# A change to a kernel

A Trainium2 kernel in raw Bass. Each change is traced through the code before it is run; then its result is given, and at the end why.

## The inputs

From the reference program:

~~~python
kernel_name = 'mk_macaron_d1_jaxref_r4_38c966'
~~~

The reference program's inputs, by name, type and shape:

~~~text
L0_attn_x: float32 [4, 512, 512]
L0_attn_w_in: float32 [2560, 512]
L0_attn_w_out: float32 [512, 512]
L0_ffn_switch_w: float32 [8, 262144]
L0_ffn_switch_b: float32 [8]
L0_ffn_w1: float32 [8, 32, 32]
L0_ffn_b1: float32 [8, 32]
L0_ffn_w2: float32 [8, 32, 32]
L0_ffn_b2: float32 [8, 32]
L0_ffn_w3: float32 [512, 512]
L0_ffn_b3: float32 [512]
~~~

## The kernel

This version passes the check below. Parts that the changes do not touch are left out, as marked.

~~~python
from contextlib import ExitStack
import concourse.bass as bass
from concourse import mybir
P = 128
ALU = mybir.AluOpType
ACT = mybir.ActivationFunctionType
AX = mybir.AxisListType
F32 = mybir.dt.float32
F32R = mybir.dt.float32r
BF16 = mybir.dt.bfloat16
B, S, D = 4, 512, 512
NT = S // P
KC = D // P
E, TOPK = 8, 2
HD = 32
HPC = P // HD
CHUNK = 64
ROLES = 4
GUARD = 1e-6
LN_EPS = 1e-5
RMS_EPS = 1.1920928955078125e-07
A_MIN, A_MAX = 0.6, 0.9995
LEAST = 1.2e-38
FB = HD + 1
RT = 4
RC = HD // RT
TABLES = D + 2 * FB * E + 2 * E
PAIR = 2
HALF = PAIR * HD
WIN_PARTS = 1 + KC
PART = KC * D
JOB_A, JOB_V, JOB_K, JOB_G = range(ROLES)
OUT_JOBS = ROLES * KC
IN_JOBS = NT + OUT_JOBS
HEADS = D // HD
H_JOBS = TOPK * KC
HID = 2
class Steps:
    def __init__(self, eng, sem):
        self.eng, self.sem, self.base, self.n = eng, sem, 0, 0
    def mark(self, ins):
        self.n += 1
        ins.then_inc(self.sem, 1)
        return self.base + self.n
    def wait(self, value):
        self.eng.wait_ge(self.sem, value)
    def do(self, ins):
        self.wait(self.mark(ins))
def macaron_kernel(nc, x, w_in, w_out, switch_w, tables_in, w3, out):
    x2_dram = nc.dram_tensor("x2_dram", (B, S, D), F32).ap()
    with ExitStack() as ctx:
        def sb(name, shape, dt=F32, into=ctx):
            return into.enter_context(nc.sbuf_tensor(name, shape, dt))
        def sem(name):
            return ctx.enter_context(nc.semaphore(name))
# ... lines 56 to 106 left out
        with ExitStack() as region:
            sb("xn_pad", [P, 2 * KC * S + KC * S // 2], into=region)
            xn_h = sb("xn_h", [P, NT * D], into=region)
            xn_z = sb("xn_z", [P, NT * D], into=region)
        xt_hi = sb("xt_hi", [P, KC, S], F32R)
        xt_lo = sb("xt_lo", [P, KC, S], F32R)
        hf = sb("hf", [P, TOPK, S])
        h_hi = sb("h_hi", [P, TOPK, S], F32R)
        h_lo = sb("h_lo", [P, TOPK, S], F32R)
        z_hi = sb("z_hi", [P, KC, S], F32R)
        with ExitStack() as region:
            raw_y = sb("raw_y", [P, 2, PART], into=region)
        with ExitStack() as region:
            prod_late = sb("prod_late", [P, TOPK, FB, E], into=region)
            w_diag_late = sb("w_diag_late", [P, TOPK, PAIR, HD], into=region)
            set1 = [sb("w1_sel1", [P, TOPK, HD], into=region), sb("w2_sel1", [P, FB], into=region),
                    sb("w1_hi1", [P, P], F32R, into=region), sb("w1_lo1", [P, P], F32R, into=region),
                    sb("w2_hi1", [P, 3, HALF], F32R, into=region), sb("w2_lo1", [P, 3, HALF], F32R, into=region)]
        y_hi = sb("y_hi", [P, KC, S], F32R)
        y_lo = sb("y_lo", [P, KC, S], F32R)
        with ExitStack() as region:
            raw_x = sb("raw_x", [P, PART], into=region)
        x1p = sb("x1p", [P, NT, D])
        with ExitStack() as region:
            xn_0 = sb("xn_0", [P, NT * D], into=region)
        with ExitStack() as region:
            hf_row = sb("hf_row", [P, TOPK, S], into=region)
        decay = sb("decay", [P, S])
        q_sq = [sb(f"q_sq{i}", [P, S]) for i in range(2)]
        yt = sb("yt", [P, S])
        with ExitStack() as region:
            raw_q = sb("raw_q", [P, PART], into=region)
        qn = sb("qn", [P, NT, D])
        ident_r = sb("ident_r", [P, P], F32R)
        ident = ident_r[:].bitcast(F32)
        ones = sb("ones", [P, P])
        heads = sb("heads", [P, HD])
        head_of = heads[:, 0:HPC]
        diag = sb("diag", [P, RC])
        row_part = sb("row_part", [P, RT, B])
        row_of = sb("row_of", [P, B])
        tables = sb("tables", [P, TABLES])
        b3_half = tables[:, 0:D]
        tab = [tables[:, D + k * FB * E:D + (k + 1) * FB * E].rearrange("p (f e) -> p f e", e=E) for k in range(2)]
        b2_tab = tables[:, D + 2 * FB * E:D + 2 * FB * E + E]
        sw_bias = tables[:, D + 2 * FB * E + E:TABLES]
        pair_of = sb("pair_of", [P, PAIR])
        set0 = [sb("w1_sel0", [P, TOPK, HD]), sb("w2_sel0", [P, FB]),
                sb("w1_hi0", [P, P], F32R), sb("w1_lo0", [P, P], F32R),
                sb("w2_hi0", [P, 3, HALF], F32R), sb("w2_lo0", [P, 3, HALF], F32R)]
        stats = sb("stats", [P, NT, 6])
        mv = sb("mv", [P, B, NT, 2])
        rstd = sb("rstd", [P, B, NT])
        neg_mu = sb("neg_mu", [P, B, NT])
        shift = sb("shift", [P, B, NT])
        mv1 = sb("mv1", [P, NT, 2])
        rstd1 = sb("rstd1", [P, NT])
        neg_half = sb("neg_half", [P, HEADS])
        ms = sb("ms", [P, NT, HEADS])
        rs = sb("rs", [P, NT, HEADS])
        two = sb("two", [P, 1])
        table_out = sb("table_out", [P, 1])
        part = sb("part", [P, E])
        lmix = sb("lmix", [P, B, E])
        lg = sb("lg", [P, B, E])
        probs = sb("probs", [P, B, E])
        eq = sb("eq", [P, B, E])
# ... lines 174 to 181 left out
        b2_row = sb("b2_row", [P, 1])
        def weights(of):
            return dict(sel=of[0:2], w1_hi=of[2], w1_lo=of[3], w2_hi=of[4], w2_lo=of[5])
        ffn0 = dict(weights(set0), z_hi=z_hi, z_lo=z_lo, xt_hi=xt_hi,
                    xt_lo=xt_lo, prod=prod, w_diag=w_diag)
        late0 = dict(ffn0, prod=prod_late, w_diag=w_diag_late)
        late1 = dict(weights(set1), z_hi=z_hi1, z_lo=z_lo1, xt_hi=xt_hi1,
                     xt_lo=xt_lo1, prod=prod_late, w_diag=w_diag_late)
        hid0 = (hf, h_hi, h_lo)
        hid1 = (hf1, h_hi1, h_lo1)
        hid_row = (hf_row, h_hi_row, h_lo_row)
        first_chunk = [xa, x1p, x_chunk2, x_chunk3]
        def is_late(f):
            return isinstance(f, int) and f >= B
        def ffn_set(f):
            return (late1 if f % 2 else late0) if is_late(f) else ffn0
        def ffn_input(f):
            if isinstance(f, int) and f > B:
                return ((xa1, s_xa1, 16), (x1p, s_xa2, 16), (xa, s_xa, 16 * (B + 1)))[f - B - 1]
            if isinstance(f, int) and f == 0:
                return xa, s_x0, NT - 1
            return xa, s_xa, 16 * f
        def late_copy(b, t):
            return t >= NT - 2 and not is_first(b)
        def is_first(f):
            return isinstance(f, int) and f == 0
        def hid_set(f, c):
            if c % 2 == 0:
                return hid0
            return hid1 if is_first(f) or is_late(f) else hid_row
        banks = [ctx.enter_context(nc.psum_tensor(f"bank{i}", [P, 512], F32)) for i in range(8)]
        in_bank = banks[0:4]
        t_bank = banks[4:6]
        o_bank = banks[6:8]
        x_bank = t_bank + in_bank[2:4]
        h_bank = in_bank[0:2]
        q_bank = t_bank + in_bank[0:2]
        raw = [raw_q[:], raw_y[:, 0, :], raw_y[:, 1, :], raw_x[:], raw_y[:, 1, :]]
        part_hi = [wq_hi[:].rearrange("p k n -> p (k n)")]
        part_hi += [win_hi[:, c].rearrange("p r k n -> p (r k n)") for c in range(KC)]
        part_lo = [wq_lo[:].rearrange("p k n -> p (k n)")]
        part_lo += [win_lo[:, c].rearrange("p r k n -> p (r k n)") for c in range(KC)]
        s_small = sem("s_small")
        s_b3l = sem("s_b3l")
        s_xr = [sem(f"s_xr{i}") for i in range(2)]
        s_xc = [sem(f"s_xc{t}") for t in range(NT)]
        s_x0 = sem("s_x0")
        SW_PARTS = [1, 1, 4, 4]
        s_sw = [[sem(f"s_sw{t}_{i}") for i in range(parts)] for t, parts in enumerate(SW_PARTS)]
        s_swl = sem("s_swl")
        s_xa = sem("s_xa")
        s_xa1 = sem("s_xa1")
        s_xa2 = sem("s_xa2")
        s_w3r = sem("s_w3r")
        s_wor = sem("s_wor")
        s_raw = [sem(f"s_raw{i}") for i in range(WIN_PARTS)]
        s_x2 = sem("s_x2")
        s_out = [sem(f"s_out{t}") for t in range(NT)]
        s_pc = sem("s_pc")
        s_b3 = sem("s_b3")
        s_w3h = sem("s_w3h")
        s_woh = sem("s_woh")
        s_whi = sem("s_whi")
        s_wlo = sem("s_wlo")
        s_w3l = sem("s_w3l")
        s_wol = sem("s_wol")
        s_rv = sem("s_rv")
        s_rp = sem("s_rp")
        s_rn = sem("s_rn")
        s_rs2 = sem("s_rs2")
        s_rna = sem("s_rna")
# ... lines 253 to 293 left out
        FIRST = ["O0", "O1", "O2", "O3", "W0", "W1", "W2", "W3"]
        ROW = ["A0", "A1", "O0", "O1", "O2", "A2", "O3", "W0", "W1", "W2", "W3", "A3"]
        ROW_OUT = ["A0", "A1", "A2", "W0", "W1", "W2", "W3", "A3"]
# ... lines 297 to 299 left out
        def out_bank(name):
            return x_bank[int(name[1])] if name[0] == "O" else o_bank[int(name[1]) % 2]
        def row_bank(name):
            return x_bank[int(name[1])] if name[0] == "O" else o_bank[ROW_OUT.index(name) % 2]
        last_bank = o_bank + t_bank
        def job_first(name):
            return FIRST.index(name)
        def job_row(b, name):
            return b * len(ROW) + (row_base + ROW.index(name))
        def job_last(name):
            return last_base + int(name[1])
        def b2_of(f):
            if isinstance(f, int):
                return b2_col[:, f % B:f % B + 1]
            return b2_row[:]
        def job_ffn(f, name):
            if is_late(f):
                return job_late(f, name)
            return job_first(name) if isinstance(f, int) and f == 0 else job_row(f - 1, name)
        def job_late(f, name):
            n, r = int(name[1]), f - B
            if name[0] == "O":
                return late_base + (n if r == 0 else KC + 8 * (r - 1) + 2 * n + 1)
            return late_base + KC + (8 * r + 2 * n if r < B - 1 else 8 * (B - 1) + n)
        EVENTS = [(0, t, 0, B) for t in range(NT)]
        EVENTS += [(1, t, 0, B - 1) for t in range(NT)]
        EVENTS += [(1, t, B - 1, B) for t in range(NT)]
        FEW, LAST = NT, 2 * NT
        xn_of = [[xnw, xnr, xnw, xnr], [xnw, xnr, xn_h, xn_z]]
        def normed(n):
            _, t, lo, hi = EVENTS[n]
            if n < FEW + 2:
                return n + 1
            assert n >= LAST
            return n - 1
        LATE_PIECES = []
        for i in range(WIN_PARTS):
            LATE_PIECES.append((NT + ROLES * i, [(8 * i, 8 * i + 8), (40 + 4 * i, 44 + 4 * i)]))
        def mm3(pe, res, a_hi, a_lo, b_hi, b_lo, start, stop, onto=False):
            pe.matmul(res, a_hi, b_hi, start=start, stop=False, skip_group_check=onto)
            pe.matmul(res, a_hi, b_lo, start=False, stop=False, skip_group_check=onto)
            return pe.matmul(res, a_lo, b_hi, start=False, stop=stop, skip_group_check=onto)
        block = ctx.enter_context(nc.Block())
        @block.sync
        def _(sp):
            def row_of(src, f):
                return src[f].rearrange("(t p) d -> p t d", p=P)
            def chunk_load(src, t, rows):
                dst = xa if t % 2 == 0 else x1p
                sp.dma_start(dst[:, 0:rows], src[0:rows, t * P:(t + 1) * P, :].rearrange("b p d -> p b d")
                             ).then_inc(s_xr[t % 2], 16)
            def first_load(t):
                sp.dma_start(first_chunk[t][:], x[:, t * P:(t + 1) * P, :].rearrange("b p d -> p b d")
                             ).then_inc(s_xc[t], 16)
            def weight_load(t):
                n = E * D // SW_PARTS[t]
                src = switch_w[:, t].rearrange("p d e c -> p (d e c)")
                dst = route_w[:, t].rearrange("p d e c -> p (d e c)")
                for i in range(SW_PARTS[t]):
                    sp.dma_start(dst[:, i * n:(i + 1) * n], src[:, i * n:(i + 1) * n]).then_inc(s_sw[t][i], 16)
            first_load(0)
            for t in range(NT - 1):
                first_load(t + 1)
                weight_load(t)
            sp.dma_start(b3_half, tables_in[:, 0:D]).then_inc(s_b3l, 16)
            weight_load(NT - 1)
            sp.dma_start(tables[:, D:TABLES], tables_in[:, D:TABLES]).then_inc(s_small, 16)
            sp.wait_ge(s_x0, 2)
            sp.wait_ge(s_rn, normed(2))
            sp.wait_ge(s_sw[NT - 1][1], 16)
            sp.dma_start(w3_raw[:], w3).then_inc(s_w3r, 16)
            for i in range(WIN_PARTS - 1):
                sp.dma_start(raw[i], w_in[i]).then_inc(s_raw[i], 16)
            sp.wait_ge(s_x0, 3)
            sp.wait_ge(s_rn, normed(3))
            sp.dma_start(wo_raw[:], w_out).then_inc(s_wor, 16)
            sp.wait_ge(s_wlo, 3)
            sp.dma_start(raw[KC], w_in[KC]).then_inc(s_raw[KC], 16)
            def store_x2(b, t, src, job):
                sp.wait_ge(s_obf, job + 1)
                sp.dma_start(x2_dram[b, t * P:(t + 1) * P, :], src[:, t, :]).then_inc(s_x2, 16)
            with sp.Fori(0, B - 1) as b:
                sp.wait_ge(s_obf, b * len(ROW) + row_base)
                sp.dma_start(xa[:], row_of(x, b + 1)).then_inc(s_xa, 16)
                for t in range(NT):
                    store_x2(b, t, x1p, job_row(b, f"A{t}"))
            sp.wait_ge(s_x2, 16 * NT * (B - 1))
            sp.wait_ge(s_obf, last_base)
            chunk_load(x2_dram, 0, B - 1)
            chunk_load(x2_dram, 1, B - 1)
            def late_weights(i):
                jobs, spans = LATE_PIECES[i]
                sp.wait_ge(s_in, IN_JOBS * (B - 1) + jobs)
                for g in spans:
                    late_piece(*g)
            def late_piece(lo, hi):
                cols = slice(lo * E * HD, hi * E * HD)
                sp.dma_start(route_w[:].rearrange("p t d e c -> p (t d e c)")[:, cols],
                             switch_w.rearrange("p t d e c -> p (t d e c)")[:, cols]).then_inc(s_swl, 16)
            late_weights(0)
            late_weights(1)
            sp.wait_ge(s_rn, normed(FEW))
            chunk_load(x2_dram, 2, B - 1)
            late_weights(2)
            sp.wait_ge(s_rn, normed(FEW + 1))
            chunk_load(x2_dram, 3, B - 1)
            late_weights(3)
            sp.wait_ge(s_rna, 1)
            sp.dma_start(xa[:], row_of(x2_dram, 0)).then_inc(s_xa, 16)
            late_weights(4)
            sp.wait_ge(s_y, KC * B)
# ... lines 411 to 428 left out
        def _(pe):
            def route(phase):
                if phase == 1:
                    pe.wait_ge(s_obf, last_base + 1)
                    pe.wait_ge(s_swl, 16 * (2 * WIN_PARTS + 1))
                for t in range(NT):
                    if phase == 0 and t == NT - 1:
# ... lines 436 to 453 left out
            def logits(phase):
                if phase == 1:
                    pe.wait_ge(s_obf, last_base + 2)
                pe.wait_ge(s_mix, phase + 1)
                pe.matmul(o_bank[1][:, 0:B * E], ones[:], lmix[:].rearrange("p b e -> p (b e)"),
                          start=True, stop=True).then_inc(s_lg, 1)
            def t1(f, c, after_row, after_ffn):
                if c == 0:
                    pe.wait_ge(s_xn, NT * (f + 1))
                if after_ffn:
                    pe.wait_ge(s_obf, job_late(f - 1, f"O{c}") + 1)
                elif after_row is not None:
                    if c < 2:
                        pe.wait_ge(s_qm, KC * after_row + KC - 1 + c)
# ... lines 468 to 480 left out
            def hidden(f, c, after_row):
# ... lines 482 to 486 left out
                for k in range(PAIR):
                    if after_row is not None and c == 0:
                        pe.wait_ge(s_ina, OUT_JOBS * after_row + 15 + k)
                    elif not (isinstance(f, int) and f == 0 and c == 0):
                        pe.wait_ge(s_gelu, H_JOBS * f + PAIR * (c - 1) + k + 1)
                half = [slice(k * HALF, (k + 1) * HALF) for k in range(PAIR)]
# ... lines 493 to 500 left out
            def experts_out(f, c):
                use = ffn_set(f)
                if c == 0:
                    pe.wait_ge(s_sel[1], f + 1)
                _, hi, lo = hid_set(f, c)
                for k in range(PAIR):
                    pe.wait_ge(s_hl, H_JOBS * f + PAIR * c + k + 1)
                    out_cols = slice(HALF, 3 * HALF) if k == 0 else slice(0, 2 * HALF)
                    mm = mm3(pe, x_bank[c][:], use["w2_hi"][:].rearrange("p j c -> p (j c)")[:, out_cols],
                             use["w2_lo"][:].rearrange("p j c -> p (j c)")[:, out_cols], hi[:, k, :],
                             lo[:, k, :], False, k == PAIR - 1, True)
                mm.then_inc(s_ob, 1)
            def project(t, bank, a_hi, a_lo, w_hi, w_lo, chunks=range(KC), chunk_wait=lambda k: None):
                tok = slice(t * P, (t + 1) * P)
                for k in chunks:
                    chunk_wait(k)
                    mm = mm3(pe, bank[:], a_hi[:, k, tok], a_lo[:, k, tok], w_hi[:, k, :], w_lo[:, k, :],
                             k == 0, k == KC - 1)
                if chunks[-1] == KC - 1:
                    mm.then_inc(s_ob, 1)
            def w3_tile(f, t, bank, free):
                use = ffn_set(f)
                def z_ready(k):
                    if t == 0:
                        pe.wait_ge(s_obf, job_ffn(f, f"O{k}") + 1)
                if free is not None:
                    pe.wait_ge(s_obf, free + 1)
                project(t, bank, use["z_hi"], use["z_lo"], w3_hi, w3_lo, chunk_wait=z_ready)
            def w3_ahead():
                pe.wait_ge(s_w3h, 1)
                pe.wait_ge(s_w3l, 1)
                bank = out_bank("W0")
                for k in range(KC - 1):
                    pe.wait_ge(s_zh, k + 1)
                    pe.matmul(bank[:], z_hi[:, k, 0:P], w3_hi[:, k, :], start=(k == 0), stop=False)
                    pe.matmul(bank[:], z_hi[:, k, 0:P], w3_lo[:, k, :], start=False, stop=False)
            def w3_behind():
                bank = out_bank("W0")
                for k in range(KC - 1):
                    pe.wait_ge(s_obf, job_first(f"O{k}") + 1)
                    pe.matmul(bank[:], z_lo[:, k, 0:P], w3_hi[:, k, :], start=False, stop=False)
                k = KC - 1
                pe.wait_ge(s_zh, KC)
                pe.matmul(bank[:], z_hi[:, k, 0:P], w3_hi[:, k, :], start=False, stop=False)
                pe.matmul(bank[:], z_hi[:, k, 0:P], w3_lo[:, k, :], start=False, stop=False)
                pe.wait_ge(s_obf, job_first(f"O{k}") + 1)
                pe.matmul(bank[:], z_lo[:, k, 0:P], w3_hi[:, k, :], start=False, stop=True).then_inc(s_ob, 1)
            def w3_late(f, t):
                free = job_late(f, f"W{t - 2}") if t >= 2 else job_late(f - 1, f"W{t + 2}") if f > B else None
                w3_tile(f, t, out_bank(f"W{t}"), free)
            def out_tile(b, t, bank, chunks=range(KC)):
                if t == 0:
                    pe.wait_ge(s_yh, KC * b + chunks[-1] + 1)
                    pe.wait_ge(s_yl, KC * b + chunks[-1] + 1)
                project(t, bank, y_hi, y_lo, wo_hi, wo_lo, chunks)
            def t2(b, t):
                if t == 0:
                    pe.wait_ge(s_gelu, H_JOBS * (b + 1))
                pe.wait_ge(s_xn1, NT * b + t + 1)
                for c in range(KC):
                    tp = pe.transpose(in_bank[t][:, c * P:(c + 1) * P],
                                      xnw[:, t * D + c * P:t * D + (c + 1) * P], ident[:])
                tp.then_inc(s_t2, 1)
            def q_tile(b, t, first):
                bank, tok = q_bank[t], slice(t * P, (t + 1) * P)
                if first and t == 0:
                    pe.wait_ge(s_whi, 1)
                pe.wait_ge(s_t2h, NT * b + t + 1)
# ... lines 569 to 571 left out
                for k in range(KC):
                    pe.matmul(bank[:], xl[:, k, tok], wq_hi[:, k, :], start=False, stop=False)
                if first and t == 0:
                    pe.wait_ge(s_wlo, 1)
                pe.wait_ge(s_t2a, NT * b + t + 1)
                for k in range(KC):
                    mm = pe.matmul(bank[:], xbf[:, k, tok], wq_lo[:, k, :], start=False, stop=(k == KC - 1))
                mm.then_inc(s_in, 1)
            def q_back(b, c):
                pe.wait_ge(s_qn, NT * (b + 1))
                if c >= 2:
                    pe.wait_ge(s_qm, KC * b + c - 1)
                for t in range(NT):
                    mm = pe.transpose(t_bank[c % 2][:, t * P:(t + 1) * P], qn[:, t, c * P:(c + 1) * P], ident[:])
                mm.then_inc(s_qt, 1)
            def in_part(b, first):
                for t in range(NT):
                    q_tile(b, t, first)
                    if first and t < 2:
                        t2(b, t + 2)
                for c in range(KC):
                    if first:
                        pe.wait_ge(s_whi, c + 2)
                        pe.wait_ge(s_wlo, c + 2)
                    for r in range(ROLES):
                        bank = in_bank[(r + 2) % 4]
# ... lines 598 to 612 left out
                def do(name, chunks=range(KC)):
                    n, bank = int(name[1]), row_bank(name)
                    if name[0] == "O":
                        experts_out(f, n)
                        return
                    i = ROW_OUT.index(name)
                    free = job_row(b, ROW_OUT[i - 2]) if i >= 2 else job_row(b, ROW[0]) - 1
                    if name[0] == "W":
                        w3_tile(f, n, bank, free)
                    else:
                        if chunks[0] == 0:
                            pe.wait_ge(s_obf, free + 1)
                        if isinstance(b, int) and b == 0 and name == "A0":
                            pe.wait_ge(s_woh, 1)
                            pe.wait_ge(s_wol, 1)
                        out_tile(b, n, bank, chunks)
# ... lines 629 to 709 left out
        def _(act):
            def load_table(func):
                act.activation(table_out[:], two[:], func)
            def route_exp(phase):
                act.wait_ge(s_sh, phase + 1)
                act.activation(probs[:], lg[:], ACT.Exp).then_inc(s_exp, 1)
            def t1_out(f, c):
                use = ffn_set(f)
                act.wait_ge(s_t1, KC * f + c + 1)
                act.activation(use["xt_hi"][:, c, :], x_bank[c][:], ACT.Copy).then_inc(s_t1e, 1)
            def gelu(f, c):
                if c == 0:
                    act.wait_ge(s_b1, f + 1)
                for k in range(TOPK):
                    act.wait_ge(s_h, H_JOBS * f + TOPK * c + k + 1)
                    if not (is_first(f) and c < 2):
                        act.wait_ge(s_hl, H_JOBS * f + TOPK * (c - HID) + k + 1)
                    act.activation(hid_set(f, c)[0][:, k, :], h_bank[k][:], ACT.Gelu,
                                   bias=ffn_set(f)["sel"][1][:, HD:FB]).then_inc(s_gelu, 1)
            def hidden_hi(f, c, read_job):
                src, hi, _ = hid_set(f, c)
                if read_job is not None:
                    act.wait_ge(s_ob, read_job + 1)
                for k in range(TOPK):
                    act.wait_ge(s_gelu, H_JOBS * f + TOPK * c + k + 1)
                    act.activation(hi[:, k, :], src[:, k, :], ACT.Copy).then_inc(s_hh, 1)
            def second_hi(f, c):
                src, hi, _ = hid_set(f, c)
                if c == 0:
                    act.wait_ge(s_sel[1], f + 1)
                elif c >= HID:
                    act.wait_ge(s_ob, job_ffn(f, f"O{c - HID}") + 1)
                act.wait_ge(s_gelu, H_JOBS * f + TOPK * c + TOPK)
                act.activation(hi[:, 1, :], src[:, 1, :], ACT.Copy).then_inc(s_hh, 1)
            def z_out(f, c):
                act.wait_ge(s_ob, job_ffn(f, f"O{c}") + 1)
                use = ffn_set(f)
                act.activation(use["z_hi"][:, c, :], x_bank[c][:], ACT.Identity,
                               bias=b2_of(f)).then_inc(s_zh, 1)
            def ffn(f, begun):
                t1_out(f, 0)
                load_table(ACT.Gelu)
                t1_out(f, 1)
                begun()
                t1_out(f, 2)
                gelu(f, 0)
                second_hi(f, 0)
                t1_out(f, 3)
                gelu(f, 1)
                second_hi(f, 1)
                for c in range(KC):
                    z_out(f, c)
                    if c < 2:
                        gelu(f, c + 2)
                        second_hi(f, c + 2)
            def t2_out(b):
                for t in range(NT):
                    act.wait_ge(s_t2, NT * b + t + 1)
                    src = in_bank[t][:].rearrange("p (c s) -> p c s", c=KC)
                    cols = slice(t * P, (t + 1) * P)
                    act.activation(xh[:, :, cols], src, ACT.Copy).then_inc(s_t2h, 1)
                    if late_copy(b, t):
                        continue
                    act.activation(xbf[:, :, cols], src, ACT.Copy).then_inc(s_t2a, 1)
                for t in range(NT):
                    if late_copy(b, t):
                        act.wait_ge(s_t2v, NT * b + t + 1)
                        cols = slice(t * P, (t + 1) * P)
                        act.activation(xbf[:, :, cols], in_bank[t][:].rearrange("p (c s) -> p c s", c=KC),
                                       ACT.Copy).then_inc(s_t2a, 1)
            def y_out(b, c):
                act.wait_ge(s_y, KC * b + c + 1)
                act.activation(y_hi[:, c, :], yt[:], ACT.Copy).then_inc(s_yh, 1)
            def group(b, c):
                def bank(r):
                    act.wait_ge(s_in, IN_JOBS * b + NT + ROLES * c + r + 1)
                    return in_bank[(r + 2) % 4][:]
                if c >= 1:
                    y_out(b, c - 1)
                src = bank(JOB_A)
                act.activation(decay[:], src, ACT.Sigmoid, bias=two[:]).then_inc(s_ina, 1)
                src = bank(JOB_V)
                act.activation(vt[:], src, ACT.Copy).then_inc(s_ina, 1)
                src = bank(JOB_K)
                act.activation(kt[:], src, ACT.Tanh).then_inc(s_ina, 1)
                src = bank(JOB_G)
                act.activation(gt[:], src, ACT.Sigmoid).then_inc(s_ina, 1)
            def q_square(b, t):
                act.wait_ge(s_in, IN_JOBS * b + t + 1)
                if t >= 2:
                    act.wait_ge(s_qr, NT * b + t - 1)
                act.activation(q_sq[t % 2][:], q_bank[t][:], ACT.Square).then_inc(s_sq, 1)
            def attention(b, between=lambda c: None):
                for t in range(NT):
                    q_square(b, t)
                for c in range(KC):
                    group(b, c)
                    between(c)
            def row_ffn(b):
                def begun():
                    y_out(b, KC - 1)
                ffn(b + 1, begun)
                t2_out(b + 1)
                load_table(ACT.Sigmoid)
            def split_in(g):
                act.wait_ge(s_raw[g], 16)
                act.activation(part_hi[g], raw[g], ACT.Copy).then_inc(s_whi, 1)
            def first_ffn():
                for c in range(KC):
                    t1_out(0, c)
                act.wait_ge(s_w3r, 16)
                act.activation(w3_hi[:], w3_raw[:], ACT.Copy, scale=0.5).then_inc(s_w3h, 1)
                route_exp(0)
                load_table(ACT.Gelu)
                gelu(0, 0)
                second_hi(0, 0)
                gelu(0, 1)
                second_hi(0, 1)
                for c in range(KC):
                    if c == KC - 1:
                        split_in(0)
                    z_out(0, c)
                    if c < 2:
                        gelu(0, c + 2)
                        second_hi(0, c + 2)
            for t in range(1, NT):
                act.wait_ge(s_xc[t], 16)
                if t == 1:
                    act.wait_ge(s_rn, normed(0))
                act.activation(xa[:, t, :], first_chunk[t][:, 0, :], ACT.Copy).then_inc(s_x0, 1)
            act.wait_ge(s_b3l, 16)
            act.activation(b3_half, b3_half, ACT.Copy, scale=0.5).then_inc(s_b3, 1)
            act.wait_ge(s_pc, 1)
            first_ffn()
            split_in(1)
            split_in(2)
            t2_out(0)
            load_table(ACT.Sigmoid)
            split_in(3)
            def weights(c):
                if c == 0:
                    split_in(4)
                if c == 1:
                    act.wait_ge(s_wor, 16)
                    act.activation(wo_hi[:], wo_raw[:], ACT.Copy).then_inc(s_woh, 1)
            attention(0, weights)
            row_ffn(0)
            with act.Fori(1, B - 1) as b:
                attention(b)
                row_ffn(b)
            def route_norm(t):
                act.wait_ge(s_rs2, t + 1)
                for b in range(B - 1):
                    dst = xn_of[1][t][:].rearrange("p (d b c) -> p d b c", b=B, c=RC)[:, :, b, :]
                    src = (xa if t % 2 == 0 else x1p)[:, b, :].rearrange("p (d c) -> p d c", c=RC)
                    ins = act.activation(dst, src, ACT.Identity, scale=rstd[:, b, t:t + 1], bias=shift[:, b, t:t + 1])
                ins.then_inc(s_rna, 1)
            def row_norm(f, row, dst):
                src, *loaded = ffn_input(f)
                if f == B:
                    act.wait_ge(s_yl, KC * B)
                else:
                    act.wait_ge(s_rm, 2 * NT)
                act.wait_ge(*loaded)
                for t in range(NT):
                    act.activation(dst[:, t * D:(t + 1) * D], src[:, t, :], ACT.Identity,
                                   scale=rstd[:, row, t:t + 1], bias=shift[:, row, t:t + 1]).then_inc(s_xn, 1)
            attention(B - 1, lambda c: route_norm(c) if c == 2 else None)
            y_out(B - 1, KC - 1)
            route_norm(NT - 1)
            row_norm(B, 0, xn_0)
            load_table(ACT.Exp)
            for c in range(KC):
                t1_out(B, c)
            route_exp(1)
            load_table(ACT.Gelu)
            for c in range(2):
                gelu(B, c)
                hidden_hi(B, c, None)
# ... lines 889 to 933 left out
            def route_rstd(n):
                _, t, lo, hi = EVENTS[n]
                pool.wait_ge(s_rv, n + 1)
                pool.tensor_tensor(rstd[:, lo:hi, t], mv[:, lo:hi, t, 1], neg_half[:, 0:hi - lo],
                                   ALU.pow).then_inc(s_rp, 1)
                if FEW <= n < LAST:
                    pool.wait_ge(s_rp, n + 1)
                    pool.tensor_tensor(shift[:, lo:hi, t], neg_mu[:, lo:hi, t], rstd[:, lo:hi, t],
                                       ALU.mult).then_inc(s_rs2, 1)
            def residual_bias(f, t):
                ap = ffn_input(f)[0][:, t, :]
                pool.wait_ge(s_xn, NT * f + t + 1)
                pool.tensor_tensor(ap, ap, b3_half, ALU.add).then_inc(s_xb, 1)
            def ln_rstd(b):
                for t in range(NT):
                    pool.wait_ge(s_v1, NT * b + t + 1)
                    pool.tensor_tensor(rstd1[:, t:t + 1], mv1[:, t, 1:2], neg_half[:, 0:1],
                                       ALU.pow).then_inc(s_p1, 1)
            def q_rstd(b, t):
                pool.wait_ge(s_ms, NT * b + t + 1)
                pool.tensor_tensor(rs[:, t, :], ms[:, t, :], neg_half[:], ALU.pow).then_inc(s_rs, 1)
# ... lines 955 to 988 left out
        def _(ve):
            own = Steps(ve, s_ve)
            def route_src(n):
                phase, t, lo, hi = EVENTS[n]
                slot = first_chunk[t] if phase == 0 else (xa if t % 2 == 0 else x1p)
                return lambda b: x1[:, t, :] if lo > 0 else slot[:, b, :]
            def route_stats(n):
                phase, t, lo, hi = EVENTS[n]
                src = route_src(n)
                if lo == 0:
                    if phase == 0:
                        ve.wait_ge(s_xc[t], 16)
                    else:
                        ve.wait_ge(s_xr[t % 2], 16 * (t // 2 + 1))
                for b in range(lo, hi):
                    m = own.mark(ve.bn_stats(stats[:, b, :], src(b)))
                return m
            def route_var(n, m):
                phase, t, lo, hi = EVENTS[n]
                own.wait(m)
                for b in range(lo, hi):
                    m = own.mark(ve.bn_aggr(mv[:, b, t, :], stats[:, b, :]))
                own.wait(m)
                if FEW <= n < LAST:
                    ve.tensor_scalar(neg_mu[:, lo:hi, t], mv[:, lo:hi, t, 0], -1.0, None, ALU.mult)
                ve.tensor_scalar(mv[:, lo:hi, t, 1], mv[:, lo:hi, t, 1], LN_EPS, None, ALU.add).then_inc(s_rv, 1)
# ... lines 1015 to 1029 left out
                def over_e(ap):
                    return ap.unsqueeze(2).to_broadcast([P, B, E])
# ... lines 1032 to 1052 left out
            def gate(phase):
# ... lines 1054 to 1066 left out
                own.wait(m)
            def select(row, f, n, gates=lambda: None):
                use = ffn_set(f)
                w_diag = use["w_diag"]
# ... lines 1071 to 1087 left out
                else:
# ... lines 1089 to 1102 left out
                    hi, lo = use["w2_hi"][:, 1, :], use["w2_lo"][:, 1, :]
                    if not isinstance(f, int):
                        own.mark(ve.tensor_copy(b2_row[:], b2_col[:, bass.ds(row, 1)]))
                own.do(ve.tensor_copy(hi, full))
                ve.tensor_tensor(lo, full, hi, ALU.subtract).then_inc(s_sel[n], 1)
                ve.wait_ge(s_sel[n], f + 1)
            def normalise(f, row):
                src, *loaded = ffn_input(f)
                ve.wait_ge(*loaded)
                for t in range(NT):
                    ve.tensor_scalar(xnw[:, t * D:(t + 1) * D], src[:, t, :], mv[:, bass.ds(row, 1), t, 0],
                                     rstd[:, bass.ds(row, 1), t], ALU.subtract, ALU.mult).then_inc(s_xn, 1)
            def split_hidden(f, c, read_job):
                src, hi, lo = hid_set(f, c)
                for k in range(TOPK):
                    ve.wait_ge(s_gelu, H_JOBS * f + TOPK * c + k + 1)
                    if k == 0 and read_job is not None:
                        ve.wait_ge(s_ob, read_job + 1)
                    if k == 1:
                        ve.wait_ge(s_hh, KC * f + c + 1)
                    else:
                        own.do(ve.tensor_copy(hi[:, k, :], src[:, k, :]))
                    ve.tensor_tensor(lo[:, k, :], src[:, k, :], hi[:, k, :], ALU.subtract).then_inc(s_hl, 1)
            def hidden_lo(f, c):
                src, hi, lo = hid_set(f, c)
                for k in range(TOPK):
                    ve.wait_ge(s_hh, H_JOBS * (f - B) + TOPK * c + KC * B + k + 1)
                    ve.tensor_tensor(lo[:, k, :], src[:, k, :], hi[:, k, :], ALU.subtract).then_inc(s_hl, 1)
            def xt_split(f, c):
                ve.wait_ge(s_t1e, KC * f + c + 1)
                use = ffn_set(f)
                ve.tensor_tensor(use["xt_lo"][:, c, :], x_bank[c][:], use["xt_hi"][:, c, :],
                                 ALU.subtract).then_inc(s_xtl, 1)
            def z_split(f, c, bank):
                use = ffn_set(f)
                ve.wait_ge(s_zh, KC * f + c + 1)
                ve.scalar_tensor_tensor(out=use["z_lo"][:, c, :], in0=bank[:], scalar=b2_of(f),
                                        in1=use["z_hi"][:, c, :], op0=ALU.add, op1=ALU.subtract).then_inc(s_obf, 1)
            def w3_add(f, t, job, bank):
                ve.wait_ge(s_xb, NT * f + t + 1)
                ve.wait_ge(s_ob, job + 1)
                ve.tensor_tensor(x1[:, t, :], bank[:], ffn_input(f)[0][:, t, :],
                                 ALU.add).then_inc(s_obf, 1)
            def norm1(f, t):
                ve.wait_ge(s_p1, NT * f + t + 1)
                ve.tensor_scalar(xnw[:, t * D:(t + 1) * D], x1[:, t, :], mv1[:, t, 0:1], rstd1[:, t:t + 1],
                                 ALU.subtract, ALU.mult).then_inc(s_xn1, 1)
            def w3_norm(f, t, job, bank):
                first = isinstance(f, int) and f == 0
                if t == NT - 1:
                    t2_lo(f, 0)
                    if first:
                        norm1(f, t - 1)
                w3_add(f, t, job, bank)
                ve.wait_ge(s_obf, job + 1)
                m = own.mark(ve.bn_stats(stats[:, t, :], x1[:, t, :]))
                own.wait(m)
                if 1 <= t < NT - 1:
                    norm1(f, t - 1)
                else:
                    ve.tensor_copy(fence[:], neg_half[:, 0:1])
                own.do(ve.bn_aggr(mv1[:, t, :], stats[:, t, :]))
                ve.tensor_scalar(mv1[:, t, 1:2], mv1[:, t, 1:2], LN_EPS, None, ALU.add).then_inc(s_v1, 1)
                if t == NT - 1:
                    if first:
                        t2_lo(f, 1)
                    else:
                        norm1(f, t - 1)
                    norm1(f, t)
                    for u in range(2 if first else 1, NT):
                        t2_lo(f, u)
            def out_add(t, job, bank, src, dst):
                ve.wait_ge(s_ob, job + 1)
                ve.tensor_tensor(dst[:, t, :], src[:, t, :], bank[:], ALU.add).then_inc(s_obf, 1)
            def t2_lo(b, t):
                if late_copy(b, t):
                    ve.wait_ge(s_t2h, NT * b + t + 1)
                else:
                    ve.wait_ge(s_t2a, NT * b + t + 1)
                cols = slice(t * P, (t + 1) * P)
                ve.tensor_tensor(xl[:, :, cols], in_bank[t][:].rearrange("p (c s) -> p c s", c=KC),
                                 xh[:, :, cols], ALU.subtract).then_inc(s_t2v, 1)
            def q_mean(b, t):
                ve.wait_ge(s_sq, NT * b + t + 1)
                ve.tensor_reduce(ms[:, t, :], q_sq[t % 2][:].rearrange("p (h c) -> p h c", c=HD), AX.X,
                                 ALU.add).then_inc(s_qr, 1)
                ve.wait_ge(s_qr, NT * b + t + 1)
                ve.tensor_scalar(ms[:, t, :], ms[:, t, :], 1.0 / HD, RMS_EPS, ALU.mult, ALU.add).then_inc(s_ms, 1)
            def q_scale(b, t):
                ve.wait_ge(s_rs, NT * b + t + 1)
                ve.tensor_tensor(qn[:, t, :].rearrange("p (h c) -> p h c", c=HD),
                                 q_bank[t][:].rearrange("p (h c) -> p h c", c=HD),
                                 rs[:, t, :].unsqueeze(2).to_broadcast([P, HEADS, HD]), ALU.mult).then_inc(s_qn, 1)
            def group(b, c, gap=lambda c: None):
                job = OUT_JOBS * b + ROLES * c
                ve.wait_ge(s_ina, job + JOB_A + 1)
                own.do(ve.tensor_scalar(decay[:], decay[:], A_MIN, A_MAX, ALU.max, ALU.min))
                first = decay[:].rearrange("p (n s) -> p n s", s=CHUNK)[:, :, 0:1]
                own.do(ve.tensor_scalar(starts[:].rearrange("p (n s) -> p n s", s=CHUNK)[:, :, 0:1], first,
                                        1.0 / GUARD, None, ALU.mult))
                pref_done = own.mark(ve.tensor_tensor_scan(pref[:], decay[:], starts[:], 0.0, ALU.mult, ALU.max))
                if c == 0:
                    q_scale(b, NT - 1)
                gap(c)
                ve.wait_ge(s_ina, job + JOB_K + 1)
                own.do(ve.tensor_tensor(kt[:], kt[:], vt[:], ALU.mult))
                own.wait(pref_done)
                own.do(ve.scalar_tensor_tensor(out=pref[:], in0=pref[:], scalar=1.0, in1=kt[:],
                                               op0=ALU.min, op1=ALU.mult))
                own.do(ve.tensor_tensor_scan(kt[:], decay[:], pref[:], 0.0, ALU.mult, ALU.add))
                ve.wait_ge(s_qt, KC * b + c + 1)
                ve.tensor_tensor(yt[:], t_bank[c % 2][:], kt[:], ALU.mult).then_inc(s_qm, 1)
                ve.wait_ge(s_qm, KC * b + c + 1)
                own.do(ve.tensor_tensor(yt[:], yt[:], vt[:], ALU.subtract))
                ve.wait_ge(s_ina, job + JOB_G + 1)
                own.do(ve.tensor_tensor(yt[:], yt[:], gt[:], ALU.mult))
                ve.tensor_tensor(yt[:], yt[:], vt[:], ALU.add).then_inc(s_y, 1)
            def y_low(b, c):
                ve.wait_ge(s_yh, KC * b + c + 1)
                ve.tensor_tensor(y_lo[:, c, :], yt[:], y_hi[:, c, :], ALU.subtract).then_inc(s_yl, 1)
            def split_in(g):
                ve.wait_ge(s_whi, g + 1)
                ve.tensor_tensor(part_lo[g], raw[g], part_hi[g], ALU.subtract).then_inc(s_wlo, 1)
            def attention(b, before, gap=lambda c: None, between=lambda t: None):
                for t in range(NT):
                    q_mean(b, t)
                    between(t)
                    if t >= 1:
                        q_scale(b, t - 1)
                for c in range(KC):
                    group(b, c, gap)
                    before(c)
                    y_low(b, c)
            for n in range(NT):
                route_var(n, route_stats(n))
                route_norm(n)
            for c in range(KC):
                xt_split(0, c)
            ve.wait_ge(s_small, 16)
            ve.wait_ge(s_pc, 1)
            choose(0)
            select(0, 0, 0)
            select(0, 0, 1, lambda: gate(0))
            split_hidden(0, 0, None)
            split_hidden(0, 1, None)
            ve.wait_ge(s_w3h, 1)
            ve.scalar_tensor_tensor(out=w3_lo[:], in0=w3_raw[:], scalar=0.5, in1=w3_hi[:], op0=ALU.mult,
                                    op1=ALU.subtract).then_inc(s_w3l, 1)
            for c in range(KC):
                if c < 2:
                    split_hidden(0, c + 2, job_first(f"O{c}"))
                z_split(0, c, x_bank[c])
            split_in(0)
            for t in range(NT):
                job = job_first(f"W{t}")
                w3_norm(0, t, job, out_bank(f"W{t}"))
            split_in(1)
            own.do(ve.memset(starts[:], 0.0))
            def row(b, weights=False):
                def before(c):
                    if weights and c == 0:
                        split_in(4)
                    if weights and c == 1:
                        ve.wait_ge(s_woh, 1)
                        ve.tensor_tensor(wo_lo[:], wo_raw[:], wo_hi[:], ALU.subtract).then_inc(s_wol, 1)
                    if c == 0:
                        select(b + 1, b + 1, 0)
                        select(b + 1, b + 1, 1)
                    if c == 1:
                        normalise(b + 1, b + 1)
                    if c == KC - 1:
                        xt_split(b + 1, 0)
                attention(b, before, between=lambda t: split_in(t + 1) if weights and t in (1, 2) else None)
                xt_split(b + 1, 1)
                for name in ROW:
                    job, n = job_row(b, name), int(name[1])
                    bank = row_bank(name)
                    if name[0] == "O":
                        if n == 0:
                            xt_split(b + 1, 3)
                        if n + HID < KC:
                            split_hidden(b + 1, n + HID, job)
                        z_split(b + 1, n, bank)
                        if n == 1:
                            own.do(ve.tensor_copy(x1p[:, NT - 1, :], x1[:, NT - 1, :]))
                    elif name[0] == "W":
                        w3_norm(b + 1, n, job, bank)
                    elif n < NT - 1:
                        if n == 1:
                            xt_split(b + 1, 2)
                        if n == 1:
                            split_hidden(b + 1, 1, None)
                        out_add(n, job, bank, x1, x1p)
                        if n == 0:
                            split_hidden(b + 1, 0, None)
                    else:
                        out_add(n, job, bank, x1p, x1p)
            row(0, True)
            base = own.base + own.n
            with ve.Fori(1, B - 1) as b:
                own.base, own.n = base + (b - 1) * VE_ROW_STEPS, 0
                row(b)
                assert own.n == VE_ROW_STEPS, own.n
            own.base, own.n = base + (B - 2) * VE_ROW_STEPS, 0
            def within(c):
                if c < NT - 1:
                    route_var(FEW + c, route_stats(FEW + c))
            def behind(c):
                if c < 2:
                    route_norm(FEW + c)
                elif c == 2:
                    route_var(FEW + NT - 1, route_stats(FEW + NT - 1))
            attention(B - 1, behind, within)
            for t in range(NT):
                out_add(t, job_last(f"A{t}"), last_bank[t], x1, x1)
# ... lines 1318 to 1326 left out
            select(0, B, 0)
            select(0, B, 1, lambda: gate(1))
            hidden_lo(B, 0)
            ve.wait_ge(s_rm, 2 * NT)
# ... lines 1331 to 1361 left out
VE_ROW_STEPS = 56
def kernel(**inputs):
# ... lines 1364 to 1366 left out
    a = {k.replace("L0_attn_", "").replace("L0_ffn_", ""): np.asarray(v) for k, v in inputs.items()}
    w_q = a["w_in"][0:D].reshape(D, KC, P).transpose(2, 1, 0).reshape(1, P, PART)
    w_in = a["w_in"].reshape(5, KC, P, KC, P)[[3, 2, 1, 4]].transpose(1, 4, 0, 3, 2).reshape(KC, P, PART)
    tables = np.concatenate([
        np.tile(a["b3"], (P, 1)),
        np.tile(a["w1"].transpose(2, 1, 0).reshape(HD, HD * E), (HPC, 1)), np.zeros((P, E), np.float32),
        np.tile(a["w2"].transpose(2, 1, 0).reshape(HD, HD * E), (HPC, 1)), np.tile(a["b1"].T, (HPC, 1)),
        np.tile(a["b2"].T, (HPC, 1)),
        np.tile(a["switch_b"], (P, 1))], axis=1)
    arrays = {
        "x": a["x"],
        "w_in": np.concatenate([w_q, w_in], axis=0),
        "w_out": a["w_out"].T.reshape(KC, P, D).transpose(1, 0, 2),
        "switch_w": a["switch_w"].reshape(E, NT, P, D // HD, HD).transpose(2, 1, 3, 0, 4),
# ... lines 1381 to 1385 left out
    for name, arr in arrays.items():
        arr = np.ascontiguousarray(arr)
        feed[f"in_{name}"] = arr
        args.append(nc.dram_tensor(f"in_{name}", arr.shape, mybir.dt.from_np(arr.dtype), kind="ExternalInput").ap())
    args.append(nc.dram_tensor("out_0", (B, S, D), F32, kind="ExternalOutput").ap())
# ... lines 1391 to 1394 left out
~~~

## The check

Each version is built for the chip and then run in the instruction-level simulator with its race detector on. The run must end, and the outputs must be finite and agree with the reference within bounds. A version can fail by a data race, a semaphore race, a deadlock, NaN or inf, wrong values, a read of memory that it has not written, or a refusal by the build. The simulator fills memory that was never written with NaN and refuses most reads of bytes that still belong to an earlier tile. The race detector takes semaphore waits and drains, with what follows from them, as order. Queue order serves between TensorE's matmuls and transposes, except in the row-tile case below; on another engine it does not order a compute instruction's write after an earlier compute instruction's read, whatever the distance. It also counts as data races, when nothing orders them, two engines on one PSUM bank and 32-partition quadrant, reads included; two matmuls from different row tiles of one tiling mode into one bank and quadrant; and two Pool instructions in which different Q7 cores both read or both write the same 16 partitions, the cores being counted from each operand's start partition. A wait on an engine's compute instruction covers its earlier compute instructions. Most reads of SBUF or PSUM bytes last written under another tensor's name are refused, padding included.

## Change 1, to the kernel above

~~~diff
--- before.py
+++ after.py
@@ -137,6 +137,7 @@
         with ExitStack() as region:
             raw_q = sb("raw_q", [P, PART], into=region)
         qn = sb("qn", [P, NT, D])
+        raw_o = sb("raw_o", [P, PART])
         ident_r = sb("ident_r", [P, P], F32R)
         ident = ident_r[:].bitcast(F32)
         ones = sb("ones", [P, P])
@@ -216,7 +217,7 @@
         x_bank = t_bank + in_bank[2:4]
         h_bank = in_bank[0:2]
         q_bank = t_bank + in_bank[0:2]
-        raw = [raw_q[:], raw_y[:, 0, :], raw_y[:, 1, :], raw_x[:], raw_y[:, 1, :]]
+        raw = [raw_q[:], raw_y[:, 0, :], raw_y[:, 1, :], raw_x[:], raw_o[:]]
         part_hi = [wq_hi[:].rearrange("p k n -> p (k n)")]
         part_hi += [win_hi[:, c].rearrange("p r k n -> p (r k n)") for c in range(KC)]
         part_lo = [wq_lo[:].rearrange("p k n -> p (k n)")]
@@ -368,13 +369,11 @@
             sp.wait_ge(s_rn, normed(2))
             sp.wait_ge(s_sw[NT - 1][1], 16)
             sp.dma_start(w3_raw[:], w3).then_inc(s_w3r, 16)
-            for i in range(WIN_PARTS - 1):
+            for i in range(WIN_PARTS):
                 sp.dma_start(raw[i], w_in[i]).then_inc(s_raw[i], 16)
             sp.wait_ge(s_x0, 3)
             sp.wait_ge(s_rn, normed(3))
             sp.dma_start(wo_raw[:], w_out).then_inc(s_wor, 16)
-            sp.wait_ge(s_wlo, 3)
-            sp.dma_start(raw[KC], w_in[KC]).then_inc(s_raw[KC], 16)
             def store_x2(b, t, src, job):
                 sp.wait_ge(s_obf, job + 1)
                 sp.dma_start(x2_dram[b, t * P:(t + 1) * P, :], src[:, t, :]).then_inc(s_x2, 16)
@@ -762,7 +761,7 @@
                     if c < 2:
                         gelu(f, c + 2)
                         second_hi(f, c + 2)
-            def t2_out(b):
+            def t2_out(b, between=lambda t: None):
                 for t in range(NT):
                     act.wait_ge(s_t2, NT * b + t + 1)
                     src = in_bank[t][:].rearrange("p (c s) -> p c s", c=KC)
@@ -771,6 +770,7 @@
                     if late_copy(b, t):
                         continue
                     act.activation(xbf[:, :, cols], src, ACT.Copy).then_inc(s_t2a, 1)
+                    between(t)
                 for t in range(NT):
                     if late_copy(b, t):
                         act.wait_ge(s_t2v, NT * b + t + 1)
@@ -780,7 +780,7 @@
             def y_out(b, c):
                 act.wait_ge(s_y, KC * b + c + 1)
                 act.activation(y_hi[:, c, :], yt[:], ACT.Copy).then_inc(s_yh, 1)
-            def group(b, c):
+            def group(b, c, after_a=lambda c: None):
                 def bank(r):
                     act.wait_ge(s_in, IN_JOBS * b + NT + ROLES * c + r + 1)
                     return in_bank[(r + 2) % 4][:]
@@ -788,6 +788,7 @@
                     y_out(b, c - 1)
                 src = bank(JOB_A)
                 act.activation(decay[:], src, ACT.Sigmoid, bias=two[:]).then_inc(s_ina, 1)
+                after_a(c)
                 src = bank(JOB_V)
                 act.activation(vt[:], src, ACT.Copy).then_inc(s_ina, 1)
                 src = bank(JOB_K)
@@ -843,16 +844,19 @@
             first_ffn()
             split_in(1)
             split_in(2)
-            t2_out(0)
+            t2_out(0, lambda t: q_square(0, t - HID) if t >= HID else None)
             load_table(ACT.Sigmoid)
-            split_in(3)
+            for t in range(HID, NT):
+                q_square(0, t)
             def weights(c):
                 if c == 0:
                     split_in(4)
                 if c == 1:
                     act.wait_ge(s_wor, 16)
                     act.activation(wo_hi[:], wo_raw[:], ACT.Copy).then_inc(s_woh, 1)
-            attention(0, weights)
+            for c in range(KC):
+                group(0, c, lambda c: split_in(3) if c == 0 else None)
+                weights(c)
             row_ffn(0)
             with act.Fori(1, B - 1) as b:
                 attention(b)
@@ -1169,8 +1173,12 @@
                     else:
                         norm1(f, t - 1)
                     norm1(f, t)
+                    if first:
+                        split_in(1)
                     for u in range(2 if first else 1, NT):
                         t2_lo(f, u)
+                        if first and u == 2:
+                            q_mean(0, 0)
             def out_add(t, job, bank, src, dst):
                 ve.wait_ge(s_ob, job + 1)
                 ve.tensor_tensor(dst[:, t, :], src[:, t, :], bank[:], ALU.add).then_inc(s_obf, 1)
@@ -1225,7 +1233,8 @@
                 ve.tensor_tensor(part_lo[g], raw[g], part_hi[g], ALU.subtract).then_inc(s_wlo, 1)
             def attention(b, before, gap=lambda c: None, between=lambda t: None):
                 for t in range(NT):
-                    q_mean(b, t)
+                    if t >= 1 or not is_first(b):
+                        q_mean(b, t)
                     between(t)
                     if t >= 1:
                         q_scale(b, t - 1)
@@ -1256,13 +1265,12 @@
             for t in range(NT):
                 job = job_first(f"W{t}")
                 w3_norm(0, t, job, out_bank(f"W{t}"))
-            split_in(1)
             own.do(ve.memset(starts[:], 0.0))
             def row(b, weights=False):
                 def before(c):
-                    if weights and c == 0:
+                    if weights and c == 1:
                         split_in(4)
-                    if weights and c == 1:
+                    if weights and c == 2:
                         ve.wait_ge(s_woh, 1)
                         ve.tensor_tensor(wo_lo[:], wo_raw[:], wo_hi[:], ALU.subtract).then_inc(s_wol, 1)
                     if c == 0:
@@ -1272,7 +1280,8 @@
                         normalise(b + 1, b + 1)
                     if c == KC - 1:
                         xt_split(b + 1, 0)
-                attention(b, before, between=lambda t: split_in(t + 1) if weights and t in (1, 2) else None)
+                attention(b, before, gap=lambda c: split_in(3) if weights and c == 0 else None,
+                          between=lambda t: split_in(2) if weights and t == 2 else None)
                 xt_split(b + 1, 1)
                 for name in ROW:
                     job, n = job_row(b, name), int(name[1])
~~~

### Trace

1. The diff, hunk by hunk.
 - `raw_o` [P, PART], 8 KiB per partition, is added after `qn`.
 - `raw[4]` moves from `raw_y[:, 1, :]` to `raw_o`.
 - SP loads all five weight parts in one loop. The wait on `s_wlo` 3 and the separate load go.
 - ACT `t2_out` gains `between`.
 - ACT `group` gains `after_a`.
 - ACT row 0: squares 0 and 1 run inside `t2_out`, squares 2 and 3 after the table load, and `split_in(3)` after the A gate of group 0.
 - VE `w3_norm` for FFN 0 gains `split_in(1)` and `q_mean(0, 0)`; `attention` skips that mean when `is_first(b)`.
 - VE `split_in(2)`, `split_in(3)`, `split_in(4)` and the `wo_lo` subtraction get new places.

2. Space for `raw_o`. PART = 4·512 = 2048 fp32, so 8192 bytes. It stands outside any region and after the closed `raw_q` region, so nothing printed shares its bytes. Lines 56 to 106 hold many tensors and are left out, so the total cannot be formed. This remains a risk that the printed lines cannot settle.

3. Who writes `raw_o` before it is read? `sp.dma_start(raw[i], w_in[i]).then_inc(s_raw[i], 16)` at i = 4. ACT `split_in(4)` waits for `s_raw[4]` 16, the full DMA count. VE `split_in(4)` waits for `s_whi` 5, which ACT gives afterwards. The bytes are written under the right name.

4. Does removing `sp.wait_ge(s_wlo, 3)` uncover a later SP transfer? The old wait protected the second use of `raw_y[:, 1, :]`, which is gone. The next SP command overwrites `xa` after `sp.wait_ge(s_obf, b * len(ROW) + row_base)`. FFN 0 gives eight `s_obf` increments (four `z_split`, four `w3_add`), and the last `w3_add` is the last printed reader of row 0 in `xa`; it already waited on `s_xb` for Pool. `row_base` itself is defined in an unseen line, but the index formulas (`job_first("W3")` = 7, `job_row(0, "A0")` = `row_base`) make it 8. The x1p stores wait on their own jobs. Covered by `s_obf`.

5. Part counters. ACT order is 0, 1, 2, 3, 4: `split_in(0)` in `first_ffn`, then 1 and 2, then 3 inside group 0, then 4 in `weights(0)`. VE order is 0; 1 in `w3_norm(0, 3)`; 2 in `between(2)`; 3 in `gap(0)`; 4 in `before(1)`. Each `s_whi` and `s_wlo` value still names the same part.

6. Can PE and the splits block each other? PE asks for `s_wlo` c+2 before group c. Group 0 needs 2, given before attention. Group 1 needs 3, given at t = 2. Group 2 needs 4, given in VE `gap(0)`, which needs only `s_ina` 1 and `s_whi` 4; ACT gives that fourth increment straight after the A activation of group 0. Group 3 needs 5: VE gives it after group 1, and ACT's half came after group 0. No wait points forward to its own group.

7. The moved squares. PE order in `in_part` is q_tile 0, t2 2, q_tile 1, t2 3, q_tile 2, q_tile 3. ACT at t = 2 waits for `s_t2` 3, copies `xh` and `xbf`, then `q_square(0, 0)` waits for `s_in` 1; q_tile 0 stands before t2 2. At t = 3 the square of tile 1 waits for `s_in` 2, likewise before t2 3. Lines 569 to 571 of `q_tile` are left out; any wait there for tile 0 had to be met before t2 2, so it cannot need the outputs for t = 2.

8. VE in `w3_norm(0, 3)`: t2_lo 0, norm1(2), w3_add, t2_lo 1, norm1(3), `split_in(1)`, t2_lo 2, `q_mean(0, 0)`, t2_lo 3. `split_in(1)` needs `s_whi` 2, and ACT did that before `t2_out`. t2_lo 2 needs `s_t2a` 3, incremented before `between(2)`. `q_mean(0, 0)` needs `s_sq` 1, which needs q_tile 0 and so only t2_lo 0 at most 1. t2_lo 3 needs q_tile 1 and t2 3, which do not depend on the mean. The chain ends.

9. Squares 2 and 3. `q_square(0, 2)` waits for `s_qr` 1, which is now `q_mean(0, 0)`; `q_square(0, 3)` waits for `s_qr` 2, which is `q_mean(0, 1)` at the first VE attention step. Means are then numbered 0, 1, 2, 3 once each: the skip fires only for integer 0, and `w3_norm` adds only for f == 0. Loop rows keep all four. `q_sq[0]` is rewritten only after its reduction.

10. PSUM. `q_bank` is t_bank 0, t_bank 1, in_bank 0, in_bank 1. While ACT squares t_bank 0, VE may read in_bank 2 in t2_lo 2, PE may write t_bank 1 and then in_bank 3. These are different banks. The VE `q_scale(0, 0)` read of t_bank 0 comes through `s_sq`, `s_ms` and `s_rs`, after the square.

11. Early bytes of `q_sq`. `hf_row` (4 KiB) lies over `decay` and `q_sq0`; `xn_0` (8 KiB) over `decay`, both `q_sq` and `yt`. FFN 0 uses `hid0` and `hid1`, so `hf_row` is idle, and `xn_0` belongs to the late phase. No live bytes are hit.

12. Later reads of staging. `raw_x` lies over `x1p`; its reads now reach group 0. The first new write to `x1p` is `out_add` for A0. Its `s_ob` comes from PE after group 2's `s_wlo` 4, and ACT's read precedes VE's through `s_whi`. `raw_y[:, 1]` lies over `y_lo`: `split_in(2)` runs at t = 2, and many `own.do` waits on later VE instructions separate it from `y_low(0, 0)`. `raw_y[:, 0]` lies over `y_hi`, written by ACT after `s_y` 1, which follows VE's `split_in(1)`. Queue order alone is not relied on; a semaphore wait stands in each chain. `raw_q` over `qn` is ordered by `s_whi` 1 and `s_wlo` 1 through q_tile 0.

13. `wo_lo` now comes in `before(2)`, after `s_woh` from ACT `weights(1)`. PE asks for `s_wol` only at A0. Part of the row order is left out (`row_end`), yet VE reaches `before(2)` with group 2 alone done, and A0's first chunks need `s_yl`, which VE gives in the same stretch.

14. VE step count. `split_in` and `q_mean` do not touch `own`, and the loop row passes `weights=False`, so 56 holds. The copies and subtractions are as before; Square runs on ACT from PSUM to SBUF. Legal.

15. Weighing. No cycle and no unordered pair appears in the printed lines. The riskiest new access is VE `split_in(3)` reading `raw_x` late over `x1p`; the path `s_wlo` 4, PE group 2, `s_ob` closes it. The remaining doubt is the 8 KiB in an unseen total. The forecast is a pass.

Verdict before the run: it passes the check (chance of passing: 80 in 100).

### Result

The version passed the check. It also gave the right result on a Trainium2 chip.

## Why change 1 passed

A near version read memory that it had not written, or went out of bounds:

~~~text
RuntimeError: Attempt to read data for sbuf tensor raw_y (id: 57) accessed memory that's potentially conflicting with
  - y_lo (line 53, 
~~~

From that version to this one:

~~~diff
--- before.py
+++ after.py
@@ -138,4 +138,5 @@
             raw_q = sb("raw_q", [P, PART], into=region)
         qn = sb("qn", [P, NT, D])
+        raw_o = sb("raw_o", [P, PART])
         ident_r = sb("ident_r", [P, P], F32R)
         ident = ident_r[:].bitcast(F32)
@@ -217,5 +218,5 @@
         h_bank = in_bank[0:2]
         q_bank = t_bank + in_bank[0:2]
-        raw = [raw_q[:], raw_y[:, 0, :], raw_y[:, 1, :], raw_x[:], raw_y[:, 1, :]]
+        raw = [raw_q[:], raw_y[:, 0, :], raw_y[:, 1, :], raw_x[:], raw_o[:]]
         part_hi = [wq_hi[:].rearrange("p k n -> p (k n)")]
         part_hi += [win_hi[:, c].rearrange("p r k n -> p (r k n)") for c in range(KC)]
@@ -369,11 +370,9 @@
             sp.wait_ge(s_sw[NT - 1][1], 16)
             sp.dma_start(w3_raw[:], w3).then_inc(s_w3r, 16)
-            for i in range(WIN_PARTS - 1):
+            for i in range(WIN_PARTS):
                 sp.dma_start(raw[i], w_in[i]).then_inc(s_raw[i], 16)
             sp.wait_ge(s_x0, 3)
             sp.wait_ge(s_rn, normed(3))
             sp.dma_start(wo_raw[:], w_out).then_inc(s_wor, 16)
-            sp.wait_ge(s_wlo, 3)
-            sp.dma_start(raw[KC], w_in[KC]).then_inc(s_raw[KC], 16)
             def store_x2(b, t, src, job):
                 sp.wait_ge(s_obf, job + 1)
~~~

The place that could most easily have broken is the moved `split_in(4)` on VE. It now runs in `before(1)`. VE's `attention` does `group`, `before(c)`, then `y_low(b, c)`, so `y_low(0, 0)` has already written `y_lo[:, 0, :]` when part 4 is read.

`raw_y` was allocated in a closed region. Its first 8192 bytes per partition lie under `y_hi`, and `raw_y[:, 1, :]` lies under `y_lo`. In the passing version `raw[4]` is `raw_o[:]`, a tensor with its own bytes, written only by the `raw[4]` load and read after `s_raw[4]` (ACT) and `s_whi` 5 (VE).

The near version keeps `raw_y[:, 1, :]` as `raw[4]`. Its message refuses a read of `raw_y` that conflicts with `y_lo`. The instruction is not named; VE's `split_in(4)` is the likely one, because ACT's read comes before the `s_yh` 1 that `y_low(0, 0)` waits for.

In the kernel before the change, `split_in(4)` stood in `before(0)`, ahead of `y_low(0, 0)`, which protected the shared bytes. The deciding rule, a refusal of bytes last written under another name, comes from the check and the message. With no shared buffer, the `s_wlo` 3 wait has nothing left to guard in the printed lines.

The trace in hindsight. The forecast was right. Step 3 decided it by giving part 4 its own writer and readers under `raw_o`, and steps 6 to 9 closed the reordered waits. One detail is incomplete: step 6 says that VE `gap(0)` needs only `s_ina` 1 and `s_whi` 4, but `q_scale(0, NT - 1)` stands before it in VE's `group` and waits for `s_rs` 4. That wait rests on squares that ACT does before group 0, so the conclusion of step 6 stands.

The trace passed over the main reason for the new buffer: step 12 checked `split_in(2)` against `y_lo`, but never noted that `split_in(4)` now follows `y_low(0, 0)`.

The result settles the open space total of step 2. Step 4 inferred `row_base` as 8; steps 7 and 13 rested partly on left-out lines of `q_tile` and the row order.

To carry over. When a read of a staging buffer is moved later, find which tensor shares its bytes and compare the new place with that tensor's first write; here `split_in(4)` passed `y_low(0, 0)`, so part 4 needed separate bytes.
